# A change to a kernel

A Trainium2 kernel in Tile. Each change is traced through the code before it is run; then its result is given, and at the end why.

## The inputs

The reference program's inputs, by name, type and shape:

~~~text
L0_attn_resid: float32 [4, 512, 512]
L0_attn_Wq: float32 [512, 512]
L0_attn_Wk: float32 [512, 128]
L0_attn_Wv: float32 [512, 128]
L0_attn_Wo: float32 [512, 512]
L0_ffn_W_gate: float32 [1376, 512]
L0_ffn_W_up: float32 [1376, 512]
L0_ffn_W_down: float32 [512, 1376]
~~~

## The kernel

This version passes the check below.

~~~python
import math
from contextlib import ExitStack
import numpy as np
import concourse.bass as bass
import concourse.tile as tile
from concourse import mybir
from concourse.bass import ts
from concourse.masks import make_identity
from concourse._compat import with_exitstack
F32 = mybir.dt.float32
AF = mybir.ActivationFunctionType
ALU = mybir.AluOpType
PSUM = bass.MemoryType.PSUM
B, T, D = 4, 512, 512
NH, NKV, DH = 32, 8, 16
FF = 1376
P = 128
NT = T // P
NK = D // P
NF = (FF + P - 1) // P
EPS = 1e-5
MASKED = -1e30
BIG = 3.0e38
HEAD_ROWS = np.array(
    [
        (4 * (4 * t + r) + 2 * u + hf) * DH + d
        for t in range(2)
        for u in range(2)
        for r in range(4)
        for hf in range(2)
        for d in range(DH)
    ]
)
KEY_ROWS = np.array([(4 * t + r) * DH + d for t in range(2) for r in range(4) for _ in range(2) for d in range(DH)])
ROTATE = [16 * hf + (d + 8) % 16 for hf in range(2) for d in range(DH)]
def rope_table():
    f = np.float32
    idx = np.arange(0, DH, 2, dtype=f) / f(DH)
    freq = f(1.0 / (2.0 * math.pi)) * np.power(f(500000.0), -idx)
    factor, lo, hi, length = f(32.0), f(1.0), f(4.0), f(1024.0)
    scaled = np.where(freq < lo / length, freq / factor, freq)
    smooth = np.clip((length * freq - lo) / (hi - lo), f(0.0), f(1.0))
    mixed = (f(1.0) - smooth) * (freq / factor) + smooth * freq
    freq = np.where((freq >= lo / length) & (freq <= hi / length), mixed, scaled).astype(f)
    phase = f(2.0 * math.pi) * np.arange(T, dtype=f)[None, :] * freq[:, None]
    cos, sin = np.cos(phase), np.sin(phase)
    row = np.arange(P)
    d = row % DH
    sign = np.where(d < DH // 2, -1.0, 1.0).astype(f)[:, None]
    first = (row % 32 < DH).astype(f)[:, None]
    return np.concatenate([cos[d % 8], sin[d % 8] * sign, first, f(1.0) - first], axis=1).astype(f)
@with_exitstack
def preln_block_kernel(
    ctx: ExitStack,
    tc: tile.TileContext,
    x: bass.AP,
    wq: bass.AP,
    wk: bass.AP,
    wv: bass.AP,
    wo: bass.AP,
    wg: bass.AP,
    wu: bass.AP,
    wd: bass.AP,
    rope: bass.AP,
    out: bass.AP,
):
    nc = tc.nc
    const = ctx.enter_context(tc.tile_pool(name="const", bufs=1))
    ln = ctx.enter_context(tc.tile_pool(name="ln", bufs=2))
    ident = const.tile([P, P], F32, name="ident")
    make_identity(nc, ident)
    neghalf = const.tile([P, NT], F32, name="neghalf")
    nc.gpsimd.memset(neghalf, -0.5)
    mask = const.tile([P, T], F32, name="mask")
    nc.gpsimd.memset(mask, 0.0)
    nc.gpsimd.affine_select(
        out=mask[:, T - P :],
        in_=mask[:, T - P :],
        compare_op=ALU.is_ge,
        fill=MASKED,
        base=0,
        pattern=[[-1, P]],
        channel_multiplier=1,
    )
    xs = [const.tile([P, NT, D], F32, name=f"x{b}") for b in range(B)]
    def load_x(b):
        nc.sync.dma_start(out=xs[b], in_=x[b].rearrange("(i p) d -> p i d", p=P))
    def load_w(t, src):
        nc.sync.dma_start(out=t, in_=src.rearrange("(k p) m -> p k m", p=P))
    def layernorm(b):
        mv = ln.tile([P, NT, 2], F32, tag="mv", name="mv")
        for i in range(NT):
            st = ln.tile([P, 6], F32, tag="st", name="st")
            nc.vector.bn_stats(st, xs[b][:, i, :])
            nc.vector.bn_aggr(mv[:, i, :], st)
        rstd = ln.tile([P, NT], F32, tag="rstd", name="rstd")
        nc.vector.tensor_scalar(rstd, mv[:, :, 1], EPS, None, ALU.add)
        nc.gpsimd.tensor_tensor(rstd, rstd, neghalf, ALU.pow)
        for i in range(NT):
            xn = ln.tile([P, D], F32, tag="xn", name="xn")
            nc.vector.tensor_scalar(xn, xs[b][:, i, :], mv[:, i, 0:1], rstd[:, i : i + 1], ALU.subtract, ALU.mult)
            yield i, xn
    def layernorm_transposed(b, pool, psum, tag):
        xnT = pool.tile([P, NK, T], F32, tag="xnT", name="xnT")
        for i, xn in layernorm(b):
            pt = psum.tile([P, NK, P], F32, tag=tag, name="pt")
            for k in range(NK):
                nc.tensor.transpose(pt[:, k, :], xn[:, ts(k, P)], ident)
            if i % 2:
                nc.vector.tensor_copy(xnT[:, :, ts(i, P)], pt)
            else:
                nc.scalar.copy(xnT[:, :, ts(i, P)], pt)
        return xnT
    ffw = ctx.enter_context(tc.tile_pool(name="ffw", bufs=1))
    wg_sb = ffw.tile([P, NK, FF], F32, name="wg_sb")
    wu_sb = ffw.tile([P, NK, FF], F32, name="wu_sb")
    with ExitStack() as att:
        aw = att.enter_context(tc.tile_pool(name="aw", bufs=1))
        work = att.enter_context(tc.tile_pool(name="work", bufs=1))
        ps_mm = att.enter_context(tc.tile_pool(name="ps_mm", bufs=2, space=PSUM))
        ps_sc = att.enter_context(tc.tile_pool(name="ps_sc", bufs=3, space=PSUM))
        ps_tr = att.enter_context(tc.tile_pool(name="ps_tr", bufs=2, space=PSUM))
        ps_av = att.enter_context(tc.tile_pool(name="ps_av", bufs=1, space=PSUM))
        wq_sb = aw.tile([P, NK, D], F32, name="wq_sb")
        wk_sb = aw.tile([P, NK, 2 * P], F32, name="wk_sb")
        wv_sb = aw.tile([P, NK, P], F32, name="wv_sb")
        wo_sb = aw.tile([P, NK, D], F32, name="wo_sb")
        rope_sb = aw.tile([P, 2 * T + 2], F32, name="rope_sb")
        cos, sin = rope_sb[:, 0:T], rope_sb[:, T : 2 * T]
        halves = [rope_sb[:, 2 * T + hf : 2 * T + hf + 1] for hf in range(2)]
        vs = [aw.tile([P, NT, NKV, 3 * DH], F32, name=f"v{n}") for n in range(2)]
        for v in vs:
            nc.gpsimd.memset(v, 0.0)
        load_x(0)
        load_w(wq_sb, wq)
        nc.sync.dma_start(out=rope_sb, in_=rope)
        load_w(wk_sb, wk)
        load_w(wv_sb, wv)
        load_x(1)
        load_w(wo_sb, wo)
        load_x(2)
        load_x(3)
        load_w(wg_sb, wg)
        load_w(wu_sb, wu)
        def rotated(ps, dst):
            rot = work.tile([P, T], F32, tag="rot", name="rot", bufs=2)
            nc.vector.stream_shuffle(rot, ps, ROTATE)
            nc.gpsimd.tensor_tensor(rot, rot, sin, ALU.mult)
            nc.vector.tensor_tensor(dst, ps, cos, ALU.mult)
            nc.gpsimd.tensor_tensor(dst, dst, rot, ALU.add)
        def project(w, m, xnT):
            ps = ps_mm.tile([P, T], F32, tag="mm", name="ps")
            for k in range(NK):
                nc.tensor.matmul(ps, lhsT=w[:, k, ts(m, P)], rhs=xnT[:, k, :], start=k == 0, stop=k == NK - 1)
            return ps
        for b in range(B):
            xnT = layernorm_transposed(b, work, ps_mm, "mm")
            ks, qs = [], []
            for t in range(2):
                kr = work.tile([P, T], F32, tag="kr", name="kr")
                rotated(project(wk_sb, t, xnT), kr)
                pair = []
                for hf in range(2):
                    kh = work.tile([P, T], F32, tag=f"k{t}{hf}", name="kh")
                    nc.vector.tensor_scalar(kh, kr, halves[hf], None, ALU.mult)
                    pair.append(kh)
                ks.append(pair)
            for m in range(4):
                q = work.tile([P, T], F32, tag="q", name="q", bufs=5)
                rotated(project(wq_sb, m, xnT), q)
                qs.append(q)
            v = vs[b % 2]
            pv = ps_mm.tile([P, NT, NKV, DH], F32, tag="mm", name="pv")
            for i in range(NT):
                for k in range(NK):
                    nc.tensor.matmul(
                        pv[:, i, :, :].rearrange("p g d -> p (g d)"),
                        lhsT=xnT[:, k, ts(i, P)],
                        rhs=wv_sb[:, k, :],
                        start=k == 0,
                        stop=k == NK - 1,
                    )
            nc.scalar.copy(
                v[:, :, :, DH : 2 * DH].rearrange("p i g d -> p (i g) d"), pv.rearrange("p i g d -> p (i g) d")
            )
            cx = work.tile([P, NK, T], F32, tag="cx", name="cx")
            for m in range(4):
                t = m // 2
                av = ps_av.tile([P, T], F32, tag="av", name="av")
                for i in range(NT):
                    n = P * (i + 1)
                    for hf in range(2):
                        ps4, p4, pT4 = [], [], []
                        for r in range(4):
                            rows = slice(32 * r, 32 * r + 32)
                            sc = ps_sc.tile([P, T], F32, tag="sc", name="sc")
                            nc.tensor.matmul(
                                sc[:, :n],
                                lhsT=qs[m][rows, ts(i, P)],
                                rhs=ks[t][hf][rows, :n],
                                start=True,
                                stop=True,
                            )
                            ps4.append(sc)
                        low = work.tile([P, 4], F32, tag="low", name="low", bufs=3)
                        total = work.tile([P, 4], F32, tag="total", name="total", bufs=3)
                        for r in range(4):
                            p = work.tile([P, T], F32, tag="p", name="p", bufs=6)
                            nc.vector.tensor_tensor_reduce(
                                out=p[:, :n],
                                in0=ps4[r][:, :n],
                                in1=mask[:, T - n :],
                                scale=-1.0 / math.sqrt(DH),
                                scalar=BIG,
                                op0=ALU.add,
                                op1=ALU.min,
                                accum_out=low[:, r : r + 1],
                            )
                            nc.scalar.activation(
                                p[:, :n],
                                p[:, :n],
                                AF.Exp,
                                bias=low[:, r : r + 1],
                                scale=-1.0,
                                accum_out=total[:, r : r + 1],
                            )
                            p4.append(p)
                        inv = work.tile([P, 4], F32, tag="inv", name="inv", bufs=3)
                        nc.vector.reciprocal(inv, total)
                        for r in range(4):
                            p = p4[r]
                            nc.gpsimd.tensor_scalar(p[:, :n], p[:, :n], inv[:, r : r + 1], 1.0, ALU.mult, ALU.mult)
                            pt = ps_tr.tile([P, T], F32, tag="tr", name="ptr")
                            for j in range(i + 1):
                                nc.tensor.transpose(pt[:, ts(j, P)], p[:, ts(j, P)], ident)
                            pT = work.tile([P, T], F32, tag="pT", name="pT", bufs=6)
                            if r % 2:
                                nc.vector.tensor_copy(pT[:, :n], pt[:, :n])
                            else:
                                nc.scalar.copy(pT[:, :n], pt[:, :n])
                            pT4.append(pT)
                        for j in range(i + 1):
                            for r in range(4):
                                nc.tensor.matmul(
                                    av[32 * r : 32 * r + 32, ts(i, P)],
                                    lhsT=v[:, j, 4 * t + r, DH * (1 - hf) : DH * (3 - hf)],
                                    rhs=pT4[r][:, ts(j, P)],
                                    start=hf == 0 and j == 0,
                                    stop=hf == 1 and j == i,
                                )
                nc.scalar.copy(cx[:, m, :], av)
            for i in range(NT):
                po = ps_mm.tile([P, D], F32, tag="mm", name="po")
                for m in range(4):
                    nc.tensor.matmul(po, lhsT=cx[:, m, ts(i, P)], rhs=wo_sb[:, m, :], start=m == 0, stop=m == 3)
                nc.vector.tensor_tensor(xs[b][:, i, :], po, xs[b][:, i, :], ALU.add)
    ffd = ctx.enter_context(tc.tile_pool(name="ffd", bufs=1))
    fwork = ctx.enter_context(tc.tile_pool(name="fwork", bufs=2))
    ps_g = ctx.enter_context(tc.tile_pool(name="ps_g", bufs=2, space=PSUM))
    ps_y = ctx.enter_context(tc.tile_pool(name="ps_y", bufs=2, space=PSUM))
    wd_sb = ffd.tile([P, NF, D], F32, name="wd_sb")
    whole = FF // P
    load_w(wd_sb[:, :whole, :], wd[: whole * P, :])
    nc.sync.dma_start(out=wd_sb[: FF - whole * P, whole, :], in_=wd[whole * P :, :])
    for b in range(B):
        xnT = layernorm_transposed(b, fwork, ps_y, "pt")
        h = fwork.tile([P, NF, T], F32, tag="h", name="h")
        for f in range(NF):
            m = min(P, FF - f * P)
            pg = ps_g.tile([P, T], F32, tag="pg", name="pg")
            pu = ps_g.tile([P, T], F32, tag="pu", name="pu")
            for ps, w in ((pg, wg_sb), (pu, wu_sb)):
                for k in range(NK):
                    nc.tensor.matmul(
                        ps[:m, :],
                        lhsT=w[:, k, f * P : f * P + m],
                        rhs=xnT[:, k, :],
                        start=k == 0,
                        stop=k == NK - 1,
                    )
            g = fwork.tile([P, T], F32, tag="g", name="g")
            nc.scalar.activation(g[:m, :], pg[:m, :], AF.Silu)
            nc.vector.tensor_tensor(h[:m, f, :], pu[:m, :], g[:m, :], ALU.mult)
        for i in range(NT):
            py = ps_y.tile([P, D], F32, tag="py", name="py")
            for f in range(NF):
                m = min(P, FF - f * P)
                nc.tensor.matmul(
                    py, lhsT=h[:m, f, ts(i, P)], rhs=wd_sb[:m, f, :], start=f == 0, stop=f == NF - 1
                )
            y = fwork.tile([P, D], F32, tag="y", name="y")
            nc.vector.tensor_tensor(y, py, xs[b][:, i, :], ALU.add)
            nc.sync.dma_start(out=out[b, ts(i, P), :], in_=y)
def kernel(**inputs):
    import concourse.bacc as _bacc
    from concourse.bass_utils import run_bass_kernel_spmd as _run
    a = {name: np.asarray(v) for name, v in inputs.items()}
    arrays = {
        "x": a["L0_attn_resid"],
        "wq": a["L0_attn_Wq"][:, HEAD_ROWS],
        "wk": a["L0_attn_Wk"][:, KEY_ROWS],
        "wv": a["L0_attn_Wv"],
        "wo": a["L0_attn_Wo"][HEAD_ROWS, :],
        "wg": a["L0_ffn_W_gate"].T,
        "wu": a["L0_ffn_W_up"].T,
        "wd": a["L0_ffn_W_down"].T,
        "rope": rope_table(),
    }
    nc = _bacc.Bacc("TRN2", target_bir_lowering=False, num_devices=1)
    sent, args = {}, []
    for name, v in arrays.items():
        v = np.ascontiguousarray(v)
        sent[f"in_{name}"] = v
        args.append(nc.dram_tensor(f"in_{name}", v.shape, mybir.dt.from_np(v.dtype), kind="ExternalInput").ap())
    args.append(nc.dram_tensor("out_0", (B, T, D), F32, kind="ExternalOutput").ap())
    with tile.TileContext(nc) as tc:
        preln_block_kernel(tc, *args)
    r = _run(nc, [sent], core_ids=[0])
    return r.results[0]["out_0"]
~~~

## The check

Each version is built for the chip and then run in the instruction-level simulator with its race detector on. The run must end, and the outputs must be finite and agree with the reference within bounds. A version can fail by a data race, a semaphore race, a deadlock, NaN or inf, wrong values, a read of memory that it has not written, or a refusal by the build. The simulator fills memory that was never written with NaN and refuses most reads of bytes that still belong to an earlier tile. Tile gives a tile its slot at its first write; tiles of one tag take their slots in the order in which the code first writes them, while other ready work may be reordered; a deadlock over slots is found when the kernel is built.

## Change 1, to the kernel above

~~~diff
--- before.py
+++ after.py
@@ -1,4 +1,5 @@
 import math
+from collections import deque
 from contextlib import ExitStack
 import numpy as np
 import concourse.bass as bass
@@ -31,8 +32,10 @@
         for d in range(DH)
     ]
 )
-KEY_ROWS = np.array([(4 * t + r) * DH + d for t in range(2) for r in range(4) for _ in range(2) for d in range(DH)])
+KEY_ROWS = np.array([(4 * t + r) * DH + d for r in range(4) for t in range(2) for d in range(DH)])
 ROTATE = [16 * hf + (d + 8) % 16 for hf in range(2) for d in range(DH)]
+SWAP = [(d + 16) % 32 for d in range(32)]
+GROUPS = [(b, m, hf) for b in range(B) for m in range(4) for hf in range(2)]
 def rope_table():
     f = np.float32
     idx = np.arange(0, DH, 2, dtype=f) / f(DH)
@@ -48,7 +51,8 @@
     d = row % DH
     sign = np.where(d < DH // 2, -1.0, 1.0).astype(f)[:, None]
     first = (row % 32 < DH).astype(f)[:, None]
-    return np.concatenate([cos[d % 8], sin[d % 8] * sign, first, f(1.0) - first], axis=1).astype(f)
+    ones = [(row % 32 == at).astype(f)[:, None] for at in (16, 0)]
+    return np.concatenate([cos[d % 8], sin[d % 8] * sign, first, f(1.0) - first, *ones], axis=1).astype(f)
 @with_exitstack
 def preln_block_kernel(
     ctx: ExitStack,
@@ -66,10 +70,15 @@
 ):
     nc = tc.nc
     const = ctx.enter_context(tc.tile_pool(name="const", bufs=1))
-    ln = ctx.enter_context(tc.tile_pool(name="ln", bufs=2))
+    work = ctx.enter_context(tc.tile_pool(name="work", bufs=1))
+    small = ctx.enter_context(tc.tile_pool(name="small", bufs=4))
+    ps_sc = ctx.enter_context(tc.tile_pool(name="ps_sc", bufs=1, space=PSUM))
+    ps_av = ctx.enter_context(tc.tile_pool(name="ps_av", bufs=1, space=PSUM))
+    ps_mm = ctx.enter_context(tc.tile_pool(name="ps_mm", bufs=3, space=PSUM))
+    ctx.enter_context(tc.manual_schedule())
     ident = const.tile([P, P], F32, name="ident")
     make_identity(nc, ident)
-    neghalf = const.tile([P, NT], F32, name="neghalf")
+    neghalf = const.tile([P, 1], F32, name="neghalf")
     nc.gpsimd.memset(neghalf, -0.5)
     mask = const.tile([P, T], F32, name="mask")
     nc.gpsimd.memset(mask, 0.0)
@@ -82,215 +91,371 @@
         pattern=[[-1, P]],
         channel_multiplier=1,
     )
-    xs = [const.tile([P, NT, D], F32, name=f"x{b}") for b in range(B)]
-    def load_x(b):
-        nc.sync.dma_start(out=xs[b], in_=x[b].rearrange("(i p) d -> p i d", p=P))
+    wq_sb = const.tile([P, NK, D], F32, name="wq_sb")
+    wk_sb = const.tile([P, NK, P], F32, name="wk_sb")
+    wv_sb = const.tile([P, NK, P], F32, name="wv_sb")
+    wo_sb = const.tile([P, NK, D], F32, name="wo_sb")
+    wd_sb = const.tile([P, NF, D], F32, name="wd_sb")
+    rope_sb = const.tile([P, 2 * T + 4], F32, name="rope_sb")
+    cos, sin = rope_sb[:, 0:T], rope_sb[:, T : 2 * T]
+    first, second, one16, one0 = (rope_sb[:, 2 * T + n : 2 * T + n + 1] for n in range(4))
+    halves = (first, second)
+    low = [const.tile([P, NT, P], F32, name=f"low{hf}") for hf in range(2)]
+    for t in low:
+        nc.gpsimd.memset(t, 0.0)
+    homes = [const.tile([P, NF, T], F32, name=f"home{n}") for n in range(3)]
+    def values(n):
+        return homes[n][:, 8:11, :].rearrange("p a c -> p (a c)").rearrange("p (j g d) -> p j g d", j=NT, g=NKV)
+    cx = [const.tile([P, T], F32, name=f"cx{m}") for m in range(4)]
+    e0 = const.tile([P, 4, T], F32, name="e0")
+    e1 = const.tile([P, 4, T], F32, name="e1")
+    e2 = const.tile([P, 4, 2 * P], F32, name="e2")
+    xnT = const.tile([P, NK, T], F32, name="xnT")
+    sc = ps_sc.tile([P, 4, T], F32, name="sc")
+    av = ps_av.tile([P, T], F32, name="av")
     def load_w(t, src):
         nc.sync.dma_start(out=t, in_=src.rearrange("(k p) m -> p k m", p=P))
-    def layernorm(b):
-        mv = ln.tile([P, NT, 2], F32, tag="mv", name="mv")
-        for i in range(NT):
-            st = ln.tile([P, 6], F32, tag="st", name="st")
-            nc.vector.bn_stats(st, xs[b][:, i, :])
-            nc.vector.bn_aggr(mv[:, i, :], st)
-        rstd = ln.tile([P, NT], F32, tag="rstd", name="rstd")
-        nc.vector.tensor_scalar(rstd, mv[:, :, 1], EPS, None, ALU.add)
+    def bank():
+        return ps_mm.tile([P, T], F32, tag="mm", name="mm")
+    xr = {}
+    def load_xr(b, i):
+        t = work.tile([P, D], F32, tag="xr", name="xr", bufs=5)
+        nc.sync.dma_start(out=t, in_=x[b, ts(i, P), :])
+        xr[b, i] = t
+    def normalise(dst, src):
+        st = small.tile([P, 6], F32, tag="st", name="st")
+        mv = small.tile([P, 2], F32, tag="mv", name="mv")
+        rstd = small.tile([P, 1], F32, tag="rstd", name="rstd")
+        nc.vector.bn_stats(st, src)
+        nc.vector.bn_aggr(mv, st)
+        nc.vector.tensor_scalar(rstd, mv[:, 1:2], EPS, None, ALU.add)
         nc.gpsimd.tensor_tensor(rstd, rstd, neghalf, ALU.pow)
-        for i in range(NT):
-            xn = ln.tile([P, D], F32, tag="xn", name="xn")
-            nc.vector.tensor_scalar(xn, xs[b][:, i, :], mv[:, i, 0:1], rstd[:, i : i + 1], ALU.subtract, ALU.mult)
-            yield i, xn
-    def layernorm_transposed(b, pool, psum, tag):
-        xnT = pool.tile([P, NK, T], F32, tag="xnT", name="xnT")
-        for i, xn in layernorm(b):
-            pt = psum.tile([P, NK, P], F32, tag=tag, name="pt")
-            for k in range(NK):
-                nc.tensor.transpose(pt[:, k, :], xn[:, ts(k, P)], ident)
-            if i % 2:
-                nc.vector.tensor_copy(xnT[:, :, ts(i, P)], pt)
+        nc.vector.tensor_scalar(dst, src, mv[:, 0:1], rstd, ALU.subtract, ALU.mult)
+    def transposed(xn, i):
+        pt = bank()
+        for k in range(NK):
+            nc.tensor.transpose(pt[:, ts(k, P)], xn[:, ts(k, P)], ident)
+        src = pt.rearrange("p (k q) -> p k q", k=NK)
+        if i % 2:
+            nc.vector.tensor_copy(xnT[:, :, ts(i, P)], src)
+        else:
+            nc.scalar.copy(xnT[:, :, ts(i, P)], src)
+    def projected(w, m):
+        ps = bank()
+        for k in range(NK):
+            nc.tensor.matmul(ps, lhsT=w[:, k, ts(m, P)], rhs=xnT[:, k, :], start=k == 0, stop=k == NK - 1)
+        return ps
+    def rotated(ps, dst):
+        rot = work.tile([P, T], F32, tag="rot", name="rot", bufs=3)
+        nc.vector.stream_shuffle(rot, ps, ROTATE)
+        nc.gpsimd.tensor_tensor(rot, rot, sin, ALU.mult)
+        nc.vector.tensor_tensor(dst, ps, cos, ALU.mult)
+        nc.gpsimd.tensor_tensor(dst, dst, rot, ALU.add)
+    def projections(b, n, early=False):
+        home, xa = homes[n], {}
+        def load(i):
+            if early:
+                xa[i] = xr[b, i]
             else:
-                nc.scalar.copy(xnT[:, :, ts(i, P)], pt)
-        return xnT
-    ffw = ctx.enter_context(tc.tile_pool(name="ffw", bufs=1))
-    wg_sb = ffw.tile([P, NK, FF], F32, name="wg_sb")
-    wu_sb = ffw.tile([P, NK, FF], F32, name="wu_sb")
-    with ExitStack() as att:
-        aw = att.enter_context(tc.tile_pool(name="aw", bufs=1))
-        work = att.enter_context(tc.tile_pool(name="work", bufs=1))
-        ps_mm = att.enter_context(tc.tile_pool(name="ps_mm", bufs=2, space=PSUM))
-        ps_sc = att.enter_context(tc.tile_pool(name="ps_sc", bufs=3, space=PSUM))
-        ps_tr = att.enter_context(tc.tile_pool(name="ps_tr", bufs=2, space=PSUM))
-        ps_av = att.enter_context(tc.tile_pool(name="ps_av", bufs=1, space=PSUM))
-        wq_sb = aw.tile([P, NK, D], F32, name="wq_sb")
-        wk_sb = aw.tile([P, NK, 2 * P], F32, name="wk_sb")
-        wv_sb = aw.tile([P, NK, P], F32, name="wv_sb")
-        wo_sb = aw.tile([P, NK, D], F32, name="wo_sb")
-        rope_sb = aw.tile([P, 2 * T + 2], F32, name="rope_sb")
-        cos, sin = rope_sb[:, 0:T], rope_sb[:, T : 2 * T]
-        halves = [rope_sb[:, 2 * T + hf : 2 * T + hf + 1] for hf in range(2)]
-        vs = [aw.tile([P, NT, NKV, 3 * DH], F32, name=f"v{n}") for n in range(2)]
-        for v in vs:
-            nc.gpsimd.memset(v, 0.0)
-        load_x(0)
-        load_w(wq_sb, wq)
-        nc.sync.dma_start(out=rope_sb, in_=rope)
-        load_w(wk_sb, wk)
-        load_w(wv_sb, wv)
-        load_x(1)
-        load_w(wo_sb, wo)
-        load_x(2)
-        load_x(3)
-        load_w(wg_sb, wg)
-        load_w(wu_sb, wu)
-        def rotated(ps, dst):
-            rot = work.tile([P, T], F32, tag="rot", name="rot", bufs=2)
-            nc.vector.stream_shuffle(rot, ps, ROTATE)
-            nc.gpsimd.tensor_tensor(rot, rot, sin, ALU.mult)
-            nc.vector.tensor_tensor(dst, ps, cos, ALU.mult)
-            nc.gpsimd.tensor_tensor(dst, dst, rot, ALU.add)
-        def project(w, m, xnT):
-            ps = ps_mm.tile([P, T], F32, tag="mm", name="ps")
-            for k in range(NK):
-                nc.tensor.matmul(ps, lhsT=w[:, k, ts(m, P)], rhs=xnT[:, k, :], start=k == 0, stop=k == NK - 1)
-            return ps
-        for b in range(B):
-            xnT = layernorm_transposed(b, work, ps_mm, "mm")
-            ks, qs = [], []
-            for t in range(2):
-                kr = work.tile([P, T], F32, tag="kr", name="kr")
-                rotated(project(wk_sb, t, xnT), kr)
-                pair = []
-                for hf in range(2):
-                    kh = work.tile([P, T], F32, tag=f"k{t}{hf}", name="kh")
-                    nc.vector.tensor_scalar(kh, kr, halves[hf], None, ALU.mult)
-                    pair.append(kh)
-                ks.append(pair)
-            for m in range(4):
-                q = work.tile([P, T], F32, tag="q", name="q", bufs=5)
-                rotated(project(wq_sb, m, xnT), q)
-                qs.append(q)
-            v = vs[b % 2]
-            pv = ps_mm.tile([P, NT, NKV, DH], F32, tag="mm", name="pv")
+                xa[i] = work.tile([P, D], F32, tag="xa", name="xa", bufs=3)
+                nc.sync.dma_start(out=xa[i], in_=x[b, ts(i, P), :])
+        def norm(i):
+            dst = xa[i]
+            if early:
+                dst = work.tile([P, D], F32, tag="xa", name="xa", bufs=3)
+            normalise(dst, xa[i])
+            xa[i] = dst
+        def keys():
+            kr = work.tile([P, T], F32, tag="rot", name="kr", bufs=3)
+            rotated(projected(wk_sb, 0), kr)
+            ks = work.tile([P, T], F32, tag="rot", name="ks", bufs=3)
+            nc.vector.stream_shuffle(ks, kr, SWAP)
+            for t, hf, src in ((0, 0, kr), (0, 1, ks), (1, 0, ks), (1, 1, kr)):
+                nc.gpsimd.tensor_scalar(
+                    home[:, 4 + 2 * t + hf, :], src, halves[hf], (one16, one0)[hf], ALU.mult, ALU.add
+                )
+        def vals():
+            pv = bank()
             for i in range(NT):
                 for k in range(NK):
                     nc.tensor.matmul(
-                        pv[:, i, :, :].rearrange("p g d -> p (g d)"),
+                        pv[:, ts(i, P)],
                         lhsT=xnT[:, k, ts(i, P)],
                         rhs=wv_sb[:, k, :],
                         start=k == 0,
                         stop=k == NK - 1,
                     )
             nc.scalar.copy(
-                v[:, :, :, DH : 2 * DH].rearrange("p i g d -> p (i g) d"), pv.rearrange("p i g d -> p (i g) d")
+                values(n)[:, :, :, DH : 2 * DH].rearrange("p i g d -> p (i g) d"),
+                pv.rearrange("p (a d) -> p a d", d=DH),
             )
-            cx = work.tile([P, NK, T], F32, tag="cx", name="cx")
+        def queries(m):
+            rotated(projected(wq_sb, m), home[:, m, :])
+        def begin():
+            for i in range(3):
+                load(i)
+            norm(0)
+            norm(1)
+        def tail(i):
+            transposed(xa[i], i)
+            if i == 0:
+                norm(2)
+                load(3)
+            if i == 1:
+                norm(3)
+        yield 0.0, begin
+        for i in range(NT):
+            yield 0.45, lambda i=i: tail(i)
+        yield 3.43, keys
+        yield 3.43, lambda: queries(0)
+        yield 3.6, vals
+        for m in range(1, 4):
+            yield 3.43, lambda m=m: queries(m)
+    def attended(b):
+        xn = {}
+        def outp(i):
+            po = bank()
             for m in range(4):
-                t = m // 2
-                av = ps_av.tile([P, T], F32, tag="av", name="av")
-                for i in range(NT):
-                    n = P * (i + 1)
-                    for hf in range(2):
-                        ps4, p4, pT4 = [], [], []
-                        for r in range(4):
-                            rows = slice(32 * r, 32 * r + 32)
-                            sc = ps_sc.tile([P, T], F32, tag="sc", name="sc")
-                            nc.tensor.matmul(
-                                sc[:, :n],
-                                lhsT=qs[m][rows, ts(i, P)],
-                                rhs=ks[t][hf][rows, :n],
-                                start=True,
-                                stop=True,
-                            )
-                            ps4.append(sc)
-                        low = work.tile([P, 4], F32, tag="low", name="low", bufs=3)
-                        total = work.tile([P, 4], F32, tag="total", name="total", bufs=3)
-                        for r in range(4):
-                            p = work.tile([P, T], F32, tag="p", name="p", bufs=6)
-                            nc.vector.tensor_tensor_reduce(
-                                out=p[:, :n],
-                                in0=ps4[r][:, :n],
-                                in1=mask[:, T - n :],
-                                scale=-1.0 / math.sqrt(DH),
-                                scalar=BIG,
-                                op0=ALU.add,
-                                op1=ALU.min,
-                                accum_out=low[:, r : r + 1],
-                            )
-                            nc.scalar.activation(
-                                p[:, :n],
-                                p[:, :n],
-                                AF.Exp,
-                                bias=low[:, r : r + 1],
-                                scale=-1.0,
-                                accum_out=total[:, r : r + 1],
-                            )
-                            p4.append(p)
-                        inv = work.tile([P, 4], F32, tag="inv", name="inv", bufs=3)
-                        nc.vector.reciprocal(inv, total)
-                        for r in range(4):
-                            p = p4[r]
-                            nc.gpsimd.tensor_scalar(p[:, :n], p[:, :n], inv[:, r : r + 1], 1.0, ALU.mult, ALU.mult)
-                            pt = ps_tr.tile([P, T], F32, tag="tr", name="ptr")
-                            for j in range(i + 1):
-                                nc.tensor.transpose(pt[:, ts(j, P)], p[:, ts(j, P)], ident)
-                            pT = work.tile([P, T], F32, tag="pT", name="pT", bufs=6)
-                            if r % 2:
-                                nc.vector.tensor_copy(pT[:, :n], pt[:, :n])
-                            else:
-                                nc.scalar.copy(pT[:, :n], pt[:, :n])
-                            pT4.append(pT)
-                        for j in range(i + 1):
-                            for r in range(4):
-                                nc.tensor.matmul(
-                                    av[32 * r : 32 * r + 32, ts(i, P)],
-                                    lhsT=v[:, j, 4 * t + r, DH * (1 - hf) : DH * (3 - hf)],
-                                    rhs=pT4[r][:, ts(j, P)],
-                                    start=hf == 0 and j == 0,
-                                    stop=hf == 1 and j == i,
-                                )
-                nc.scalar.copy(cx[:, m, :], av)
-            for i in range(NT):
-                po = ps_mm.tile([P, D], F32, tag="mm", name="po")
-                for m in range(4):
-                    nc.tensor.matmul(po, lhsT=cx[:, m, ts(i, P)], rhs=wo_sb[:, m, :], start=m == 0, stop=m == 3)
-                nc.vector.tensor_tensor(xs[b][:, i, :], po, xs[b][:, i, :], ALU.add)
-    ffd = ctx.enter_context(tc.tile_pool(name="ffd", bufs=1))
-    fwork = ctx.enter_context(tc.tile_pool(name="fwork", bufs=2))
-    ps_g = ctx.enter_context(tc.tile_pool(name="ps_g", bufs=2, space=PSUM))
-    ps_y = ctx.enter_context(tc.tile_pool(name="ps_y", bufs=2, space=PSUM))
-    wd_sb = ffd.tile([P, NF, D], F32, name="wd_sb")
+                nc.tensor.matmul(po, lhsT=cx[m][:, ts(i, P)], rhs=wo_sb[:, m, :], start=m == 0, stop=m == 3)
+            nc.vector.tensor_tensor(xr[b, i], po, xr[b, i], ALU.add)
+            xn[i] = work.tile([P, D], F32, tag="xa", name="xa", bufs=3)
+            normalise(xn[i], xr[b, i])
+        def begin():
+            if (b, 0) not in xr:
+                for i in range(3):
+                    load_xr(b, i)
+        def fourth():
+            if (b, 3) not in xr:
+                load_xr(b, 3)
+            transposed(xn[0], 0)
+        yield 0.0, begin
+        for i in range(3):
+            yield 3.43, lambda i=i: outp(i)
+        yield 0.45, fourth
+        yield 3.43, lambda: outp(3)
+        for i in range(1, 4):
+            yield 0.45, lambda i=i: transposed(xn[i], i)
+    wgu = {}
+    def load_f(c):
+        if c >= B * NF or c in wgu:
+            return
+        f = c % NF
+        n = min(P, FF - f * P)
+        t = work.tile([P, 2, NK, P], F32, tag="wgu", name="wgu", bufs=3)
+        for a, w in enumerate((wg, wu)):
+            load_w(t[:, a, :, :n], w[:, f * P : f * P + n])
+        wgu[c] = t
+    def hidden(b, n):
+        gs = {}
+        def half(f, a):
+            c = b * NF + f
+            if a == 0:
+                load_f(c + 2)
+            m = min(P, FF - f * P)
+            ps = bank()
+            for k in range(NK):
+                nc.tensor.matmul(
+                    ps[:m, :], lhsT=wgu[c][:, a, k, :m], rhs=xnT[:, k, :], start=k == 0, stop=k == NK - 1
+                )
+            if a == 0:
+                gs[f] = work.tile([P, T], F32, tag="g", name="g", bufs=2)
+                nc.scalar.activation(gs[f][:m, :], ps[:m, :], AF.Silu)
+            else:
+                nc.vector.tensor_tensor(homes[n][:m, f, :], ps[:m, :], gs[f][:m, :], ALU.mult)
+        for f in range(NF):
+            yield 3.43, lambda f=f: half(f, 0)
+            yield 3.43, lambda f=f: half(f, 1)
+    def down(b, n, tiles=range(NT)):
+        py = {}
+        def part(i, lo, hi):
+            if lo == 0:
+                py[i] = bank()
+            for f in range(lo, hi):
+                m = min(P, FF - f * P)
+                nc.tensor.matmul(
+                    py[i], lhsT=homes[n][:m, f, ts(i, P)], rhs=wd_sb[:m, f, :], start=f == 0, stop=f == NF - 1
+                )
+            if hi == NF:
+                nc.vector.tensor_tensor(xr[b, i], py[i], xr[b, i], ALU.add)
+                nc.sync.dma_start(out=out[b, ts(i, P), :], in_=xr[b, i])
+        for i in tiles:
+            for lo, hi in ((0, 4), (4, 8), (8, NF)):
+                yield 0.858 * (hi - lo), lambda i=i, lo=lo, hi=hi: part(i, lo, hi)
+    later = deque()
+    def do_later(n=1):
+        for _ in range(n):
+            if later:
+                later.popleft()()
+    qa = {}
+    def masked(g):
+        if g >= len(GROUPS):
+            return
+        b, m, hf = GROUPS[g]
+        qa[g] = work.tile([P, T], F32, tag="qa", name="qa", bufs=2)
+        nc.gpsimd.tensor_scalar(qa[g], homes[HOME[b]][:, m, :], halves[hf], 1.0, ALU.mult, ALU.mult)
+    def keys_of(g):
+        b, m, hf = GROUPS[g]
+        return homes[HOME[b]][:, 4 + 2 * (m // 2) + hf, :]
+    def scores(g, at):
+        if g >= len(GROUPS):
+            return
+        k, hf = keys_of(g), GROUPS[g][2]
+        for i, c in at:
+            n = P * (i + 1)
+            for r in range(4):
+                rows = slice(32 * r, 32 * r + 32)
+                nc.tensor.matmul(
+                    sc[:, r, c : c + n], lhsT=qa[g][rows, ts(i, P)], rhs=k[rows, :n], start=True, stop=True
+                )
+        for i, c in at:
+            n = P * (i + 1)
+            for r in range(4):
+                junk = work.tile([P, T], F32, tag="junk", name="junk")
+                row = 32 * r + 16 * (1 - hf)
+                nc.vector.tensor_tensor_reduce(
+                    out=junk[:, :n],
+                    in0=sc[:, r, c : c + n],
+                    in1=mask[:, T - n :],
+                    scale=-1.0,
+                    scalar=BIG,
+                    op0=ALU.add,
+                    op1=ALU.min,
+                    accum_out=low[hf][:, i, row : row + 1],
+                )
+    def lowered(g):
+        if g >= len(GROUPS):
+            return
+        pt = bank()
+        for i in range(NT):
+            nc.tensor.transpose(pt[:, ts(i, P)], low[GROUPS[g][2]][:, i, :], ident)
+        nc.vector.tensor_tensor(qa[g], qa[g], pt, ALU.add)
+    def probabilities(g, at, e, width):
+        k = keys_of(g)
+        for j, c in at:
+            for r in range(4):
+                rows = slice(32 * r, 32 * r + 32)
+                nc.tensor.matmul(
+                    sc[:, r, c : c + T - P * j], lhsT=k[rows, ts(j, P)], rhs=qa[g][rows, P * j :], start=True, stop=True
+                )
+        nc.scalar.activation(e, sc[:, :, :width], AF.Exp, scale=1.0 / math.sqrt(DH))
+        for j, c in at:
+            nc.gpsimd.affine_select(
+                out=e[:, :, c : c + P],
+                in_=e[:, :, c : c + P],
+                compare_op=ALU.is_ge,
+                fill=0.0,
+                base=0,
+                pattern=[[0, 4], [1, P]],
+                channel_multiplier=-1,
+            )
+    us = {}
+    def averages(g):
+        b, m, hf = GROUPS[g]
+        v = values(HOME[b])
+        for j, e, c in ((0, e0, 0), (1, e1, 0), (3, e1, 3 * P), (2, e2, 0)):
+            n = T - P * j
+            for r in range(4):
+                nc.tensor.matmul(
+                    av[32 * r : 32 * r + 32, P * j :],
+                    lhsT=v[:, j, 4 * (m // 2) + r, DH * (1 - hf) : DH * (3 - hf)],
+                    rhs=e[:, r, c : c + n],
+                    start=j == 0,
+                    stop=j == 2,
+                )
+        def low_half():
+            us[m] = work.tile([P, T], F32, tag="us", name="us")
+            nc.scalar.mul(cx[m], av, first)
+            nc.scalar.mul(us[m], av, second)
+        def high_half():
+            nc.vector.scalar_tensor_tensor(cx[m], av, second, cx[m], ALU.mult, ALU.add)
+            nc.vector.scalar_tensor_tensor(us[m], av, first, us[m], ALU.mult, ALU.add)
+        def inverse():
+            us[m, "r"] = work.tile([P, T], F32, tag="inv", name="inv")
+            nc.vector.stream_shuffle(us[m, "r"], us[m], SWAP)
+        def reciprocal(n):
+            r = us[m, "r"][:, ts(n, 2 * P)]
+            nc.vector.reciprocal(r, r)
+            nc.gpsimd.tensor_tensor(cx[m][:, ts(n, 2 * P)], cx[m][:, ts(n, 2 * P)], r, ALU.mult)
+        if hf == 0:
+            later.append(low_half)
+        else:
+            later.append(lambda: (high_half(), inverse()))
+            later.append(lambda: reciprocal(0))
+            later.append(lambda: reciprocal(1))
+    HOME = {0: 0, 1: 1, 2: 2, 3: 1}
+    for i in range(NT):
+        load_xr(0, i)
+    load_w(wk_sb, wk)
+    nc.sync.dma_start(out=rope_sb, in_=rope)
+    load_w(wq_sb, wq)
+    load_w(wv_sb, wv)
+    for n in range(3):
+        nc.gpsimd.memset(values(n), 1.0)
+    start = list(projections(0, 0, early=True))
+    for cost, step in start[:-3]:
+        step()
+    load_w(wo_sb, wo)
     whole = FF // P
     load_w(wd_sb[:, :whole, :], wd[: whole * P, :])
     nc.sync.dma_start(out=wd_sb[: FF - whole * P, whole, :], in_=wd[whole * P :, :])
-    for b in range(B):
-        xnT = layernorm_transposed(b, fwork, ps_y, "pt")
-        h = fwork.tile([P, NF, T], F32, tag="h", name="h")
-        for f in range(NF):
-            m = min(P, FF - f * P)
-            pg = ps_g.tile([P, T], F32, tag="pg", name="pg")
-            pu = ps_g.tile([P, T], F32, tag="pu", name="pu")
-            for ps, w in ((pg, wg_sb), (pu, wu_sb)):
-                for k in range(NK):
-                    nc.tensor.matmul(
-                        ps[:m, :],
-                        lhsT=w[:, k, f * P : f * P + m],
-                        rhs=xnT[:, k, :],
-                        start=k == 0,
-                        stop=k == NK - 1,
-                    )
-            g = fwork.tile([P, T], F32, tag="g", name="g")
-            nc.scalar.activation(g[:m, :], pg[:m, :], AF.Silu)
-            nc.vector.tensor_tensor(h[:m, f, :], pu[:m, :], g[:m, :], ALU.mult)
-        for i in range(NT):
-            py = ps_y.tile([P, D], F32, tag="py", name="py")
-            for f in range(NF):
-                m = min(P, FF - f * P)
-                nc.tensor.matmul(
-                    py, lhsT=h[:m, f, ts(i, P)], rhs=wd_sb[:m, f, :], start=f == 0, stop=f == NF - 1
-                )
-            y = fwork.tile([P, D], F32, tag="y", name="y")
-            nc.vector.tensor_tensor(y, py, xs[b][:, i, :], ALU.add)
-            nc.sync.dma_start(out=out[b, ts(i, P), :], in_=y)
+    masked(0)
+    scores(0, ((3, 0),))
+    start[-3][1]()
+    scores(0, ((2, 0), (0, 3 * P)))
+    start[-2][1]()
+    scores(0, ((1, 2 * P),))
+    start[-1][1]()
+    masked(1)
+    lowered(0)
+    def fill(steps, upto, done):
+        while steps and done + steps[0][0] / 2 <= upto:
+            cost, step = steps.popleft()
+            step()
+            done += cost
+        return done
+    def slot(b, steps):
+        steps = deque(steps)
+        total = sum(cost for cost, _ in steps)
+        gaps = 5 * 8
+        done, n = 0.0, 0
+        def gap():
+            nonlocal done, n
+            n += 1
+            done = fill(steps, total * n / gaps, done)
+        for g in range(8 * b, 8 * b + 8):
+            probabilities(g, ((0, 0),), e0, T)
+            do_later()
+            gap()
+            scores(g + 1, ((3, 0),))
+            gap()
+            probabilities(g, ((1, 0), (3, 3 * P)), e1, T)
+            do_later()
+            gap()
+            scores(g + 1, ((2, 0), (0, 3 * P)))
+            gap()
+            probabilities(g, ((2, 0),), e2, 2 * P)
+            scores(g + 1, ((1, 2 * P),))
+            masked(g + 2)
+            gap()
+            lowered(g + 1)
+            averages(g)
+        for cost, step in steps:
+            step()
+    def first_chunks(c):
+        return 0.0, lambda: (load_f(c), load_f(c + 1))
+    slot(0, [*projections(1, 1), *projections(2, 2), first_chunks(0)])
+    do_later(len(later))
+    slot(1, [*attended(0), *hidden(0, 0), *down(0, 0)])
+    do_later(len(later))
+    slot(2, [*attended(1), *hidden(1, 0), *projections(3, 1), *down(1, 0)])
+    do_later(len(later))
+    slot(3, [*attended(2), *hidden(2, 2), *down(2, 2, range(2))])
+    do_later(len(later))
+    rest = list(down(2, 2, range(2, NT)))
+    last = list(attended(3))
+    for steps in (last[:4], rest[:3], last[4:6], rest[3:], last[6:], hidden(3, 0), down(3, 0)):
+        for cost, step in steps:
+            step()
 def kernel(**inputs):
     import concourse.bacc as _bacc
     from concourse.bass_utils import run_bass_kernel_spmd as _run
~~~

### Trace

1. The diff in order.
- `KEY_ROWS` shrinks to 128 rows ordered r, t, d. `SWAP` and `GROUPS` appear. `rope` gains two one-hot columns, so it is 1028 wide.
- Pools become `const`, `work`, `small`, `ps_sc`, `ps_av`, `ps_mm`, under `manual_schedule`.
- Whole-kernel tiles: `low`, three `homes` (queries 0-3, keys 4-7, values 8-10, later the FF hidden state), `cx`, `e0`-`e2`, `xnT`, `sc`, `av`.
- `xr` (5), `xa` (3), `rot` (3), `wgu` (3), `qa` (2), `us`, `inv` and `junk` (1 each) rotate.
- Attention is recast as transposed scores; work is interleaved by `slot` and `later`.

2. Space.
- `const`: 512+4+2048+8192+2048+2048+8192+22528+4112+4096+67584+8192+8192+8192+4096+8192 = 158228 bytes.
- `work`: 10240+6144+6144+12288+4096+4096+2048×3 = 49152.
- `small`, with each tile rounded to 32 bytes: 384.
- The total is about 207.8 kB against about 212,800 bytes, so it fits with about 5 KB spare.
- PSUM: `sc` 4 banks, `av` 1, `mm` 3, exactly 8.

3. Do the key layouts match? `kr` row 32r+16t+d holds head 4t+r. With (t,hf)=(0,0) the source is `kr` and `first` keeps t=0; (0,1) takes `ks`, whose second half is t=0 after `SWAP`; (1,0) and (1,1) follow likewise. The added column puts 1 at row 16 for hf=0 and row 0 for hf=1. `HEAD_ROWS` makes m=2t+u, and `m // 2` picks t. Both pointer scalars are fp32 in SBUF, legal for that engine.

4. Is the maximum subtracted at the right row? `masked` zeroes the other half of `qa`, so the 1 in `k` adds nothing during `scores`. The reduce yields -max of the masked raw score into column `32 * r + 16 * (1 - hf)` of `low[hf]`; the other columns are memset to 0. `lowered` transposes it, so `qa` gains -max at row 32r+16 for hf=0, where `k` holds 1. The product is score minus max, and `Exp` applies 1/4. `lowered` reads one PSUM operand, as the Trainium skill's PSUM page requires of a VectorE instruction.

5. The causal side. Row key p and query q keep q-p ≥ 0 through `pattern=[[0, 4], [1, P]]`, `channel_multiplier=-1`. Blocks with query tile below j are never computed. Could `Exp` overflow above the diagonal before the fill? It needs a scaled gap near 88; normalised inputs make that unlikely, though no printed line bounds it.

6. Banks of `sc`. Row tile r always writes `sc[:, r, ...]`, bank r, so two row tiles never share a bank. `scores(g + 1, ((1, 2 * P),))` writes columns 256-511 while `Exp` reads 0-255 of the same banks; these are one tensor, which the framework orders by bank. Every matmul there has start and stop, so cleared bits harm no open sum.

7. `av`. Quadrant r holds head r; j=0 starts and covers all 512 columns, then j=1, 3 and 2 add to suffixes. A start clears only its own quadrant of the bank, per the same PSUM page, so r=1 does not clear r=0. Values are laid out ones, value, ones: hf=0 gives value then sum, hf=1 sum then value. `us` gathers sums swapped, and `SWAP` aligns them with `cx`.

8. Does `averages` overwrite `av` before it is read?
- Group 0 queues `low_half`; group 1 runs it before `averages(1)`, which queues three entries.
- Group 2 runs `high_half` with `inverse`, then `reciprocal(0)`, then `averages(2)` queues another.
- Group 3 runs `reciprocal(1)`, then `low_half`, before `averages(3)`.
- The pattern repeats and each slot is flushed. `us` and `inv`, one buffer each, are finished before their next write.

9. `cx` against the previous batch's `outp`. The first overwrite of `cx[0]` is in the slot's second group after five gaps. Slot 3 totals 15.52+75.46+18.88=109.86, so five gaps allow 13.73. `outp(3)` starts at 10.74 and needs 12.455, so it is issued. Slots 1 and 2 allow 16.1 and 18.9. Emission order therefore supplies the old `cx` to all four calls.

10. Late projections. In slot 2 the total is 151.28 and `projections(3, 1)` ends at 113.5. `masked(24)` comes after 34 of 40 gaps, 128.6, so the queries exist. Slot 0 ends batch 1 at 22.55 of 45.1, also before `masked(8)`. Home 1 keeps its ones because no `hidden` writes it; homes 0 and 2 are overwritten only after attention of batches 0 and 2.

11. Can a slot wait on a later line?
- `xr`: (3,0) follows (1,3), (3,1) and (3,2) follow (2,0) and (2,1), all stored in slot 3 or before. (3,3) follows (2,2), stored by `rest[:3]`, which precedes `last[4:6]`.
- `xa`: `fourth` transposes `xn[0]` before `outp(3)` takes the fourth tile.
- `wgu`: at c=1 chunk 3 takes chunk 0's slot after `half(0, 1)`; the last trips stop at 44.
- `qa`: `masked(g + 2)` follows the last `probabilities(g)`.
- `rot`: `kr`, its rotation and `ks` are three.
- `mm`: a `down` tile spans about three gaps, with at most one `lowered` between parts in most trips, so three banks suffice.

12. First reads. `values(n)` is 3×512=1536=4×8×48 and is memset before `vals`. `e1` is filled by 384+128 columns, `e2` by 256. Chunk f=10 loads 96 columns and uses m=96; `wd_sb` rows match. `xnT` is rewritten only after the previous `hidden` or projections were issued.

13. No failure was found. The riskiest new access is `low_half` writing `cx[0]` against slot 3's `outp(3)`; `done + steps[0][0] / 2 <= upto` gives 12.455 ≤ 13.73 and closes it. Remaining doubt lies in the build's acceptance of the manual schedule and in the unmasked `Exp`. The forecast is a pass.

Verdict before the run: it passes the check (chance of passing: 80 in 100).

### Result

The version passed the check. It also gave the right result on a Trainium2 chip.

## Why change 1 passed

A near version deadlocked:

~~~text
DeadlockException: Deadlock detected!
Tile xr_4844 (needed by I-4845, InstDMACopy from kernel.py::123) is waiting for a slot of tag 'xr' (without tag= or offset=, a tile's tag is its name) of pool 'work' (bufs=5); all of that tag's slots are held by xr_3806, xr_3808, xr_4838, xr_4840, xr_4842.
Tile mm_4946 (needed by I-4947, InstMatmult from kernel.py::137) is waiting for a slot of tag 'mm' (without tag= or offset=, a tile's tag is its name) of pool 'ps_mm' (bufs=3); all of that tag's slots are held by mm_4911, mm_4926, mm_4940.
If the tiles on a line above must be live at the same time, raise bufs= for their tag or give some of them another tag.
[cut]
~~~

From that version to this one:

~~~diff
--- before.py
+++ after.py
@@ -223,10 +223,14 @@
         def begin():
             if (b, 0) not in xr:
-                for i in range(NT):
+                for i in range(3):
                     load_xr(b, i)
+        def fourth():
+            if (b, 3) not in xr:
+                load_xr(b, 3)
+            transposed(xn[0], 0)
         yield 0.0, begin
         for i in range(3):
             yield 3.43, lambda i=i: outp(i)
-        yield 0.45, lambda: transposed(xn[0], 0)
+        yield 0.45, fourth
         yield 3.43, lambda: outp(3)
         for i in range(1, 4):
@@ -444,5 +448,5 @@
     slot(1, [*attended(0), *hidden(0, 0), *down(0, 0)])
     do_later(len(later))
-    slot(2, [*projections(3, 1), *attended(1), *hidden(1, 0), *down(1, 0)])
+    slot(2, [*attended(1), *hidden(1, 0), *projections(3, 1), *down(1, 0)])
     do_later(len(later))
     slot(3, [*attended(2), *hidden(2, 2), *down(2, 2, range(2))])
~~~

The tightest place is the `xr` tag with `bufs=5`. At the tail the last loads recycle slots: (3,0), (3,1) and (3,2) take those of (1,3), (2,0) and (2,1), all stored by the end of slot 3. (3,3) takes the slot of (2,2), stored only by `rest[:3]`. `for i in range(3)` in `begin`, with `fourth` as the first step of `last[4:6]`, puts that load after the store.

The near version loaded all four in `begin`, inside `last[:4]`. Its message fits: the two old holders are likely (2,2) and (2,3), xr_4838, xr_4840 and xr_4842 are (3,0) to (3,2), and xr_4844 is (3,3). Its load sat on the sync queue ahead of the store that frees the slot. The `mm` line follows from it: counting tiles and instructions gives mm_4911 as `outp(3)`, waiting for (3,3), mm_4926 as the `down` tile of (2,3), and mm_4940 and mm_4946 as the transposes of tiles 1 and 2.

The slot 2 line prevents another fault, not run. With `projections(3, 1)` first (22.55), five gaps allow 18.9 of 151.28, so `low_half` would overwrite `cx[0]` before any `outp` of batch 1.

The deciding rule, slot reuse against emission order, comes from the code and the message.

The trace in hindsight. The forecast was right. Step 11 decided it: it names (3,3) as following (2,2), "stored by `rest[:3]`, which precedes `last[4:6]`", the order the near version lacked. Step 9's count for `cx` closes the other difference. The claim that three `mm` banks suffice rested on an estimate, "in most trips"; the build settles it. The result also settles acceptance of the manual schedule, and shows the unmasked `Exp` of step 5 does no damage on the tested inputs, though no printed line bounds it.

To carry over. When a manually ordered kernel loads the next batch's tiles through a rotating tag, pair each load with the tile whose slot it takes and check that the store freeing that slot is emitted earlier. When steps are reordered in a slot, recount whether each old reader is issued before the first overwrite.
